# A change to a kernel

A Trainium2 kernel in raw Bass. Each change is traced through the code before it is run; then its result is given, and at the end why.

## The inputs

From the reference program:

~~~python
kernel_name = 'mk_recurrent_d1_jaxref_r2_96d178'
~~~

The reference program's inputs, by name, type and shape:

~~~text
L0_attn_x: float32 [8, 1024, 512]
L0_attn_local_qkv_w: float32 [512, 384]
L0_attn_sparse_qkv_w: float32 [512, 384]
L0_attn_memory_bank: float32 [64, 128]
L0_attn_memory_proj_w: float32 [512, 128]
L0_attn_mem_out_w: float32 [256, 128]
L0_attn_mem_out_b: float32 [128]
L0_attn_pred_in_w: float32 [512, 128]
L0_attn_pred_in_b: float32 [128]
L0_attn_pred1_w: float32 [128, 256]
L0_attn_pred1_b: float32 [256]
L0_attn_pred2_w: float32 [256, 128]
L0_attn_pred2_b: float32 [128]
L0_attn_warboss_w: float32 [512, 512]
L0_attn_warboss_b: float32 [512]
L0_ffn_w1: float32 [512, 2048]
L0_ffn_b1: float32 [2048]
L0_ffn_w2: float32 [2048, 512]
L0_ffn_b2: float32 [512]
~~~

## The kernel

This version passes the check below. Parts that the changes do not touch are left out, as marked.

~~~python
from contextlib import ExitStack
import concourse.bass as bass
from concourse import mybir
F32 = mybir.dt.float32
F32R = mybir.dt.float32r
I32 = mybir.dt.int32
ALU = mybir.AluOpType
ACT = mybir.ActivationFunctionType
AX_X = mybir.AxisListType.X
P = 128
B, S, D = 8, 1024, 512
HD, MEM = 128, 64
WIDTH = 2048
KT = D // P
HALF = 512
TILES = S // P
HTILES = HALF // P
CH = WIDTH // P
TOPK = max(1, int(S * 0.1))
ROUNDS = (TOPK + 7) // 8
ROUNDS_S = (TOPK // 2 + 7) // 8
SCALE = HD ** -0.5
EPS = 1e-5
# ... lines 24 to 30 stand in the diff
NJ = len(JOBS)
BANKS = 8
U_KS, U_KL, U_VL, U_VS = 0, 2, 4, 6
# ... lines 34 to 41 left out
def build(nc, x, w, out):
    xnT_d = nc.dram_tensor("xnT_scratch", [2 * B, P, KT, 2, HALF], F32)
    kv_d = nc.dram_tensor("kv_scratch", [B, P, 8, 2, HALF], F32)
    tile_d = nc.dram_tensor("tile_scratch", [B * TILES, P, 2, 4, P], F32)
    ffn_d = nc.dram_tensor("ffn_scratch", [CH, P, 2, 2, D], F32)
    with ExitStack() as outer:
        def sb(name, shape, dt):
            return outer.enter_context(nc.sbuf_tensor(name, shape, dt))
# ... lines 50 to 70 stand in the diff
        def sem(name):
            return ctx.enter_context(nc.semaphore(name))
        wp_hi = sb("wp_hi", [P, KT, 8 * P], F32R)
        wp_lo = sb("wp_lo", [P, KT, 8 * P], F32R)
        sm = sb("sm", [P, 7, P], F32)
        sm_hi = sb("sm_hi", [P, 7, P], F32R)
        sm_lo = sb("sm_lo", [P, 7, P], F32R)
        bkT = sb("bkT", [P, 2, MEM], F32)
        bkT_s = sb("bkT_s", [P, 2, 2, MEM], F32R)
# ... lines 80 to 87 stand in the diff
        b_mo = sb("b_mo", [P, 1], F32)
        xin = sb("xin1", [P, HTILES, D], F32)
        stats = sb("stats", [P, HTILES, 6], F32)
# ... lines 91 to 94 left out
        xn = sb("xn", [P, HTILES, D], F32)
# ... lines 96 to 105 left out
        mscore = sb("mscore", [P, HTILES, MEM], F32)
        einv = sb("einv", [P, HTILES], F32)
        we = sb("we", [P, HTILES, 2, MEM], F32)
# ... lines 109 to 112 left out
        ffn = sb("ffn", [P, 2, 2, D], F32R)
# ... lines 114 to 118 left out
        rows_in = sem("rows_in")
# ... lines 120 to 123 left out
        kv_l = sem("kv1_l")
        tiles_l = sem("tiles_l")
# ... lines 126 to 132 stand in the diff
        bkT_split = sem("bkT_split")
        bm_ps = sem("bm_ps")
# ... lines 135 to 169 left out
        with nc.Block() as block:
            @block.sync
            def _(sp):
# ... lines 173 to 176 left out
                for k in range(KT):
                    pairs = wp[:, k, 2 * P:8 * P].rearrange("p (i h n) -> p i h n", h=2, n=P)
                    for head, weights in enumerate((w["local_qkv_w"], w["sparse_qkv_w"])):
# ... lines 180 to 184 left out
                sp.dma_start(sm[:, 0:2, :], w["mem_out_w"].rearrange("(k p) n -> p k n", p=P)).then_inc(sm_in, 16)
                sp.dma_start(sm[:, 2:4, :], w["pred1_w"].rearrange("p (k n) -> p k n", k=2)).then_inc(sm_in, 16)
                sp.dma_start(sm[:, 4:6, :], w["pred2_w"].rearrange("(k p) n -> p k n", p=P)).then_inc(sm_in, 16)
                sp.dma_start(sm[0:MEM, 6, :], w["memory_bank"]).then_inc(sm_in, 16)
                sp.dma_start(b_pi[:, :], column("pred_in_b")).then_inc(sm_in, 16)
                sp.dma_start(b_p2[:, :], column("pred2_b")).then_inc(sm_in, 16)
                sp.dma_start(b_mo[:, :], column("mem_out_b")).then_inc(sm_in, 16)
# ... lines 192 to 200 stand in the diff
                sp.dma_start(xin[:, :, :], x[0, HALF:S, :].rearrange("(t p) d -> p t d", p=P)).then_inc(x_in, 16)
                def load_ffn(chunk):
# ... lines 203 to 209 left out
                def steps(b):
                    for hh in range(2):
                        n = 2 * b + hh
                        nb = (b + 1) & (B - 1)
# ... lines 214 to 218 left out
                        sp.dma_start(xnT_d[bass.ds(n, 1), :, :, :, :].rearrange("a p k s n -> p (a k s) n"),
                                     xnT[:, hh, :, :, :].bitcast(F32).rearrange("p k s n -> p (k s) n")).then_inc(xnT_st, 16)
                        def store_kv(first_slot):
                            own = slice(first_slot, first_slot + 2)
                            sp.dma_start(kv_d[bass.ds(b, 1), :, :, :, :]
# ... lines 224 to 228 left out
                        sp.dma_start(ffn_d[bass.ds(n, 1), :, :, :, :].rearrange("a p s i n -> p (a s i n)"),
                                     ffn[:, :, :, :].bitcast(F32).rearrange("p s i n -> p (s i n)")).then_inc(ffn_st, 16)
                        wait_alone(sp, tiles_l, 4 * n + 4, sp_passed)
                        sp.dma_start(tile_d[bass.ds(n * HTILES, HTILES), :, :, :, :]
# ... lines 233 to 236 left out
                        load_ffn((n + 1) & (CH - 1))
# ... lines 238 to 240 left out
                with sp.Fori(1, B) as b:
                    steps(b)
                sp.wait_ge(xnT_st, 16 * 2 * B)
                sp.wait_ge(kv_st, 16 * 4 * B)
                sp.wait_ge(tiles_st, 16 * 2 * B)
                sp.wait_ge(ffn_st, 16 * 2 * B)
# ... lines 247 to 266 stand in the diff
                                    (ww_lo[:, k - KT, :], ww[:, k - KT, :], ww_hi[:, k - KT, :]))
                    pool.tensor_tensor(lo_, src, hi.bitcast(F32), ALU.subtract).then_inc(w_split, 1)
                def left(value, hi, ready):
                    pool.tensor_tensor(value, value.bitcast(F32), hi.bitcast(F32), ALU.subtract).then_inc(ready, 1)
                def steps(b):
                    for hh in range(2):
                        n = 2 * b + hh
                        for name, slot in (("ql", T_QL), ("qs", T_QS), ("kl", "kl"), ("ks", "ks"), ("p2", T_PRED),
# ... lines 275 to 278 left out
                            elif name in ("v01", "v23"):
                                c = slice(2 * P * slot, 2 * P * (slot + 1))
# ... lines 281 to 287 left out
                with pool.Fori(1, B) as b:
                    steps(b)
            @block.scalar
            def _(act):
                act.wait_ge(mp_in, 32)
                for k in range(KT):
                    act.wait_ge(w_in[k], 32)
                    nc.scalar.activation(wp_hi[:, k, :], wp[:, k, :], ACT.Copy).then_inc(w_h, 1)
                act.wait_ge(sm_in, 16 * SM_LOADS)
                for k in range(KT):
                    act.wait_ge(job_done, k + 1)
                    nc.scalar.activation(xnT32[:, k, :], ps[:, k, :], ACT.Copy)
                    nc.scalar.activation(xnT[:, 0, k, HI, :], ps[:, k, :], ACT.Copy).then_inc(bank_read, 1)
                act.wait_ge(bkT_ps, 1)
                for j in range(2):
                    nc.scalar.activation(bkT[:, j, :], ps[:, BANKS - 1, 0:MEM], ACT.Copy)
                    last = nc.scalar.activation(bkT_s[:, 0, j, :], ps[:, BANKS - 1, 0:MEM], ACT.Copy)
                last.then_inc(bkT_out, 1)
                act.wait_ge(bm_ps, 1)
                nc.scalar.activation(bm[:, :], ps[:, BANKS - 1, 0:P], ACT.Copy)
                nc.scalar.activation(bm_hi[:, :], ps[:, BANKS - 1, 0:P], ACT.Copy).then_inc(bm_out, 1)
                act.wait_ge(ww_in, 16)
                for k in range(KT):
                    nc.scalar.activation(ww_hi[:, k, :], ww[:, k, :], ACT.Copy).then_inc(w_h, 1)
                def steps(b):
                    for hh in range(2):
                        n = 2 * b + hh
                        for name in JOBS:
# ... lines 316 to 375 left out
                            if name == "kl":
                                act.wait_ge(ffn_in, 32 * n + 32)
                                nc.scalar.activation(ffn[:, HI, :, :], ffn[:, LOW, :, :].bitcast(F32), ACT.Copy)\
                                    .then_inc(ffn_h, 1)
                steps(0)
                with act.Fori(1, B) as b:
                    steps(b)
            @block.vector
            def _(dve):
                def subtract(out, value, hi):
                    return nc.vector.tensor_tensor(out, value, hi.bitcast(F32), ALU.subtract)
                def layer_norm(n):
# ... lines 388 to 401 left out
                    link(nc.vector.tensor_scalar(var[:, :], mv[:, :, 1], EPS, None, ALU.add))
                    link(nc.vector.tensor_scalar(rstd[:, :].bitcast(I32), var[:, :].bitcast(I32),
                                                 -0.5, RSQRT_SEED, ALU.mult, ALU.add))
                    link(nc.vector.tensor_scalar(var[:, :], var[:, :], -0.5, None, ALU.mult))
                    for _ in range(NEWTON):
                        link(nc.vector.tensor_tensor(nt[:, :], rstd[:, :], rstd[:, :], ALU.mult))
                        link(nc.vector.tensor_tensor(nt[:, :], nt[:, :], var[:, :], ALU.mult))
                        link(nc.vector.scalar_tensor_tensor(out=rstd[:, :], in0=nt[:, :], scalar=1.5, in1=rstd[:, :],
                                                            op0=ALU.add, op1=ALU.mult))
                    for t in range(HTILES):
                        last = nc.vector.tensor_scalar(xn[:, t, :], xin[:, t, :], mv[:, t, 0:1],
                                                       rstd[:, t:t + 1], ALU.subtract, ALU.mult)
# ... lines 414 to 416 left out
                dve.wait_ge(consts, CONSTS)
                nc.vector.tensor_copy(sm_hi[:, :, :], sm[:, :, :]).then_inc(sm_split, 1)
                dve.wait_ge(sm_split, 1)
                subtract(sm_lo[:, :, :], sm[:, :, :], sm_hi[:, :, :]).then_inc(sm_split, 1)
                for k in range(KT):
                    dve.wait_ge(bank_read, k + 1)
                    subtract(xnT[:, 0, k, LOW, :], xnT32[:, k, :], xnT[:, 0, k, HI, :])\
                        .then_inc(xlo_ready, 1)
                dve.wait_ge(bkT_out, 1)
# ... lines 426 to 439 stand in the diff
                        n = 2 * b + hh
                        for name, slot in (("mp", XP), ("pi", PIN)):
                            dve.wait_ge(bank_read, done(n, name))
                            subtract(act_lo[:, slot, :], act32[:, slot, :], act_hi[:, slot, :]).then_inc(lo_ready, 1)
                        dve.wait_ge(job_done, done(n, "ms"))
                        part = ps[:, bank(hh, "ms"), :].rearrange("p (t i m) -> p t i m", i=2, m=MEM)
                        nc.vector.tensor_copy(mscore[:, :, :], part[:, :, 1, :]).then_inc(ms_step, 1)
                        dve.wait_ge(ms_step, 2 * n + 1)
                        nc.vector.tensor_tensor(mscore[:, :, :], mscore[:, :, :], part[:, :, 0, :], ALU.add)\
# ... lines 449 to 455 left out
                        for t in range(HTILES):
                            last = nc.vector.tensor_scalar(we[:, t, 1, :], we[:, t, 0, :], einv[:, t:t + 1], None,
                                                           ALU.mult)
# ... lines 459 to 464 left out
                        subtract(act_hi[MEM:P, WT, :], act32[MEM:P, WT % 2, :], act_hi[MEM:P, WT, :]).then_inc(lo_ready, 1)
                        dve.wait_ge(ghi_ready, n + 1)
                        subtract(gelu_lo[:, :, :], gelu[:, :, :], gelu_hi[:, :, :]).then_inc(lo_ready, 1)
                        for k in range(KT):
                            dve.wait_ge(bank_read, done(n, f"tr{k}"))
                            subtract(xnT[:, 1 - hh, k, LOW, :], xnT32[:, k, :], xnT[:, 1 - hh, k, HI, :]).then_inc(xlo_ready, 1)
                        layer_norm(n + 2)
                steps(0)
                with dve.Fori(1, B) as b:
                    steps(b)
            @block.tensor
            def _(pe):
                def transposes(k, bk):
                    for t in range(HTILES):
                        last = nc.tensor.transpose(ps[:, bk, t * P:(t + 1) * P], xn[:, t, k * P:(k + 1) * P],
                                                   ident[:, :])
                    return last
                pe.wait_ge(consts, CONSTS)
# ... lines 483 to 486 left out
                nc.tensor.transpose(ps[:, BANKS - 1, 0:MEM], sm[0:MEM, 6, :], ident[0:MEM, 0:MEM]).then_inc(bkT_ps, 1)
# ... lines 488 to 493 left out
                def steps(b):
                    for hh in range(2):
                        n = 2 * b + hh
                        for name in JOBS:
# ... lines 498 to 512 left out
                            elif name == "ms":
# ... lines 514 to 516 left out
                                for t in range(HTILES):
                                    c = slice(t * P, (t + 1) * P)
                                    nc.tensor.matmul(dst[:, 2 * t * MEM:2 * (t + 1) * MEM], act_hi[:, XP, c],
                                                     bkT_s[:, :, 0, :], start=True, stop=False)
                                    last = nc.tensor.matmul(dst[:, 2 * t * MEM:(2 * t + 1) * MEM], act_lo[:, XP, c],
                                                            bkT_s[:, 0, 0, :], start=False, stop=True)
                            elif name in ("p1a", "p1b"):
# ... lines 524 to 529 left out
                            elif name == "wt":
                                wait_alone(pe, wn_ready, n + 1, pe_passed)
                                for t in range(HTILES):
                                    last = nc.tensor.transpose(ps[:, bk, t * P:(t + 1) * P], we[:, t, :, :],
                                                               ident[:, :])
                            elif name == "p2":
# ... lines 536 to 539 left out
                            elif name == "mo":
# ... lines 541 to 546 left out
                                last = nc.tensor.matmul(dst, bm_lo[0:MEM, :], act_hi[0:MEM, WT, :], start=False,
                                                        stop=True)
                            elif name in ("v01", "v23"):
                                v = slice(VL * P, (VS + 1) * P)
                                for tt in range(2):
                                    t = 2 * int(name == "v23") + tt
                                    c = slice(t * P, (t + 1) * P)
# ... lines 554 to 559 left out
                                    pe.wait_ge(xn_ready, n + 2)
                                last = transposes(int(name[2]), bk)
                            last.then_inc(job_done, 1)
# ... lines 563 to 569 stand in the diff
    with ExitStack() as ctx:
        def sb(name, shape, dt):
            return ctx.enter_context(nc.sbuf_tensor(name, shape, dt))
        def sem(name):
            return ctx.enter_context(nc.semaphore(name))
# ... lines 575 to 577 left out
        ffn = sb("ffn2", [P, W_RING, 2, 2, D], F32R)
# ... lines 579 to 595 left out
        pT_s = sb("pT_s", [P, TILES, 2, P], F32R)
        at = sb("at", [P, 2, 2, P], F32)
        at_hi = sb("at_hi", [P, 2, P], F32R)
        at_lo = sb("at_lo", [P, 2, P], F32R)
# ... lines 600 to 605 stand in the diff
        acc = ctx.enter_context(nc.psum_tensor("acc", [P, HTILES, D], F32))
        ffn_in = [sem(f"ffn_in{j}") for j in range(W_RING)]
# ... lines 608 to 611 left out
        out_st = [sem(f"out_st{t}") for t in range(HTILES)]
# ... lines 613 to 616 left out
        f2_done = sem("f2_done")
        ffn_done = sem("ffn_done")
# ... lines 619 to 624 left out
        tanh_ready = sem("tanh_ready")
# ... lines 626 to 631 left out
        nml_ready = sem("nml_ready")
        masked = sem("masked")
# ... lines 634 to 645 stand in the diff
        with nc.Block() as block:
            @block.sync
            def _(sp):
                def load_ffn(C, c):
                    if not known_first(C, W_RING):
                        wait_alone(sp, f2_done, C - W_RING + 1, sp_passed)
                    sp.dma_start(ffn[:, c % W_RING, :, :, :].bitcast(F32).rearrange("p s i n -> p (s i n)"),
                                 ffn_d[c % CH, :, :, :, :].rearrange("p s i n -> p (s i n)"))\
                        .then_inc(ffn_in[c % W_RING], 16)
                def load_kv(unit, src):
                    sp.dma_start(kv[:, unit:unit + 2, :, :].bitcast(F32).rearrange("p u s n -> p (u s n)"),
                                 kv_d[bass.ds(src, 1), :, unit:unit + 2, :, :]
                                 .rearrange("a p u s n -> p (a u s n)")).then_inc(kv_in[unit], 16)
                def load_xn(h, parity, src):
                    if not known_first(h, 2):
                        wait_alone(sp, f1_done, CH * (h - 1), sp_passed)
                    for k in range(KT):
                        sp.dma_start(xnT[:, parity, k, :, :].bitcast(F32).rearrange("p s n -> p (s n)"),
                                     xnT_d[bass.ds(src, 1), :, k, :, :].rearrange("a p s n -> p (a s n)"))\
                            .then_inc(xnT_in[parity][k], 16)
                def load_tl(m, T, src):
                    if not known_first(m, TL_RING):
                        wait_alone(sp, mix_done, m - TL_RING + 1, sp_passed)
                    sp.dma_start(tl[:, T % TL_RING, :, :, :].bitcast(F32).rearrange("p i s n -> p (i s n)"),
                                 tile_d[bass.ds(src, 1), :, :, :, :].rearrange("a p i s n -> p (a i s n)"))\
# ... lines 671 to 681 left out
                def load_x(m, b, T):
                    if not known_first(m, 1):
# ... lines 684 to 686 left out
                def store(m, b, T):
                    wait_alone(sp, fin_ready, m + 1, sp_passed)
                    sp.dma_start(out[bass.ds(b, 1), T * P:(T + 1) * P, :].rearrange("a p n -> p (a n)"),
                                 gate[:, T % HTILES, :]).then_inc(out_st[T % HTILES], 16)
                def slots(b):
                    nb = (b + 1) & (B - 1)
                    for T in range(TILES):
# ... lines 694 to 707 left out
                        if not known_first(m, HTILES):
                            store(m - 4, b if T >= 4 else b - 1, (T - 4) % TILES)
                        if not known_first(m, HTILES - 1):
                            load_x(m - 3, b if T >= 3 else b - 1, (T - 3) % TILES)
                        load_ffn(C + 5, T * HC + 5)
                        if T == 0 and not known_first(b, 1):
                            wait_alone(sp, pv_done, 2 * m, sp_passed)
                            load_kv(U_VS, b)
                        if T == TILES - 1:
# ... lines 717 to 720 left out
                with sp.Fori(1, B) as b:
                    slots(b)
                for T in range(HTILES, TILES):
                    m = (B - 1) * TILES + T
                    store(m, B - 1, T)
                    if T < TILES - 1:
                        load_x(m + 1, B - 1, T + 1)
                for t in range(HTILES):
                    sp.wait_ge(out_st[t], 16 * 2 * B)
            @block.scalar
            def _(act):
                def sparse_scores(m, parity):
                    act.wait_ge(ss_done, m + 1)
                    if not known_first(m, 2):
                        act.wait_ge(masked, m - 1)
                    nc.scalar.activation(sc[:, parity, :], scores[:, :], ACT.Copy, scale=SCALE).then_inc(sc_ready, 1)
                def chunk(C, c):
                    act.wait_ge(f1_done, C + 1)
                    if not known_first(C, 2):
                        act.wait_ge(h_l, C - 1)
                        act.wait_ge(f2_done, C - 1)
                    bias = b1[:, c % CH:c % CH + 1]
                    nc.scalar.activation(h32[:, c % 2, :], hid[:, :], ACT.Relu, bias=bias)
                    nc.scalar.activation(h_hi[:, c % 2, :], hid[:, :], ACT.Relu, bias=bias).then_inc(h_h, 1)
                def transposed(i):
                    act.wait_ge(tr_done, i + 1)
                    for j in range(2):
                        if not known_first(i, 1):
                            act.wait_ge(pT_l, 2 * i - 1 + j)
                        c = slice(j * 512, (j + 1) * 512)
                        nc.scalar.activation(pT[:, j, :], scores[:, c], ACT.Copy)
                        nc.scalar.activation(pT_s[:, j * HTILES:(j + 1) * HTILES, 0, :],
                                             scores[:, c].rearrange("p (t n) -> p t n", n=P), ACT.Copy)\
                            .then_inc(pT_h, 1)
                def head_out(i, head):
# ... lines 756 to 767 stand in the diff
                def slots(b):
                    for T in range(TILES):
                        m, C, c = b * TILES + T, b * BC + T * HC, T * HC
                        h = 2 * b + T // HTILES
                        some = not known_first(m, 1)
                        sparse_scores(m, T % 2)
                        chunk(C, c)
                        if some:
# ... lines 776 to 789 stand in the diff
                        nc.scalar.activation(prob[:, 0, :], scores[:, :], ACT.Exp, bias=nml[:, :], scale=SCALE,
                                             accum_out=sums[:, 0:1]).then_inc(el_ready, 1)
                        act.wait_ge(invl_ready, m + 1)
                        nc.scalar.activation(prob[:, 0, :], prob[:, 0, :], ACT.Copy, scale=inv[:, 0:1])\
# ... lines 794 to 797 left out
                slots(0)
                with act.Fori(1, B) as b:
# ... lines 800 to 808 stand in the diff
                    return nc.gpsimd.tensor_tensor(out_, value, hi_.bitcast(F32), ALU.subtract).then_inc(ready, 1)
                def chunk(C, c):
                    pool.wait_ge(h_h, C + 1)
                    lo(h_lo[:, c % 2, :], h32[:, c % 2, :], h_hi[:, c % 2, :], h_l)
                def transposed(i):
                    for j in range(2):
                        pool.wait_ge(pT_h, 2 * i + j + 1)
                        half = slice(j * HTILES, (j + 1) * HTILES)
                        lo(pT_s[:, half, 1, :], pT[:, j, :].rearrange("p (t n) -> p t n", n=P), pT_s[:, half, 0, :], pT_l)
                def head_out(i, head):
# ... lines 819 to 821 left out
                    nc.gpsimd.tensor_tensor(at_lo[:, head, :], at[:, head, 0, :], at[:, head, 1, :], ALU.add)\
                        .then_inc(at_l, 1)
                def residual(m, T):
                    t = T % HTILES
                    pool.wait_ge(gate_ready, m + 1)
                    pool.wait_ge(mix_ready, m + 1)
                    nc.gpsimd.tensor_tensor(gate[:, t, :], gate[:, t, :], mixed[:, t, :], ALU.mult)\
# ... lines 829 to 831 left out
                    nc.gpsimd.tensor_tensor(gate[:, t, :], gate[:, t, :], xin[:, :], ALU.add)\
                        .then_inc(fin_ready, 1)
                def slots(b):
                    for T in range(TILES):
                        m, C, c = b * TILES + T, b * BC + T * HC, T * HC
                        some = not known_first(m, 1)
                        chunk(C, c)
                        if some:
                            head_out(2 * m - 2, 0)
                        if some:
                            transposed(2 * m - 1)
                        chunk(C + 1, c + 1)
                        if some:
                            head_out(2 * m - 1, 1)
                        if not known_first(m, HTILES):
# ... lines 847 to 851 left out
                with pool.Fori(1, B) as b:
                    slots(b)
                head_out(2 * B * TILES - 2, 0)
                last = (B - 1) * TILES
                residual(last + HTILES, HTILES)
                transposed(2 * B * TILES - 1)
                residual(last + HTILES + 1, HTILES + 1)
                head_out(2 * B * TILES - 1, 1)
                for T in range(HTILES + 2, TILES):
                    residual(last + T, T)
            @block.vector
            def _(dve):
                def apply_threshold(m, T):
                    dve.wait_ge(step, 1 + STEPS * (T + 1))
                    dve.wait_ge(es_ready, m + 1)
                    nc.vector.scalar_tensor_tensor(out=prob[:, 1, :], in0=sc[:, T % 2, :], scalar=kth[:, :],
                                                   in1=prob[:, 1, :], op0=ALU.is_ge, op1=ALU.mult,
# ... lines 869 to 880 stand in the diff
                        dve.wait_ge(prod_ready, m - HTILES + 1)
                    nc.vector.scalar_tensor_tensor(out=mixed[:, t, :], in0=o[:, :], scalar=0.5, in1=half_bias[:, :],
                                                   op0=ALU.mult, op1=ALU.add).then_inc(mix_ready, 1)
                def full_max(m):
# ... lines 885 to 887 left out
                    nc.vector.tensor_scalar(nml[:, :], mxl[:, :], -SCALE, None, ALU.mult).then_inc(nml_ready, 1)
# ... lines 889 to 891 left out
                def search(m, T, b):
                    done = [1 + STEPS * T]
                    r_max, r_inverse = (3, 4) if known_first(m, 1) else (R_MAX, R_INVERSE)
# ... lines 895 to 902 left out
                    for r in range(ROUNDS):
                        own = slice(8 * r, 8 * r + 8)
                        dve.wait_ge(step, l_step)
                        l_step = count(nc.vector.max(top_l[:, own], larger[:, :]))
                        if r < ROUNDS_S:
                            own_s = slice(1 + 8 * r, 9 + 8 * r)
                            dve.wait_ge(step, s_step)
# ... lines 910 to 917 stand in the diff
                            full_inverse(m)
                        if r < ROUNDS - 1:
# ... lines 920 to 925 left out
                        if r == 0:
                            nc.vector.tensor_scalar(nms[:, T % 2:T % 2 + 1], top_l[:, 0:1], -1.0, None, ALU.mult)\
# ... lines 928 to 930 left out
                    merged = count(nc.vector.tensor_tensor(ranked[:, :], top_l[:, TOPK - n:TOPK], top_s[:, ::-1],
                                                           ALU.min))
# ... lines 933 to 941 stand in the diff
                        if not known_first(m, 1):
                            apply_threshold(m - 1, (T - 1) % TILES)
                        if T == 0:
                            if not known_first(m, 1):
# ... lines 946 to 948 left out
                        search(m, T, b)
                slots(0)
# ... lines 951 to 957 stand in the diff
                def f1(C, c, h):
                    pe.wait_ge(ffn_in[c % W_RING], (16 // W_RING) * (C - c % W_RING) + 16)
                    if not known_first(C, 1):
                        pe.wait_ge(h_h, C)
                    r, parity = c % W_RING, (c // CH) % 2
                    for k in range(KT):
                        if c % CH == 0:
                            pe.wait_ge(xnT_in[parity][k], 8 * (h - parity) + 16)
                        n = slice(k * P, (k + 1) * P)
# ... lines 967 to 969 left out
                def f2(C, c, h):
                    pe.wait_ge(h_l, C + 1)
                    start = c % CH == 0
# ... lines 973 to 987 stand in the diff
                                       tl[:, r, LOW, slot, :], kv[:, unit + j, HI, :], kv[:, unit + j, LOW, :],
                                       True, True)
                    last.then_inc(done, 1)
                def transposes(i, head):
                    pe.wait_ge(pr_ready, i + 1)
                    for j in range(TILES):
                        last = nc.tensor.transpose(scores[:, j * P:(j + 1) * P], prob[:, head, j * P:(j + 1) * P],
                                                   ident[:, :])
                    last.then_inc(tr_done, 1)
                def head_out(i, unit):
                    for j in range(TILES):
                        if j % HTILES == 0:
                            pe.wait_ge(pT_l, 2 * i + 1 + j // HTILES)
                        u, c = unit + j // HTILES, slice((j % HTILES) * P, (j % HTILES + 1) * P)
                        if j == TILES - 1:
                            nc.tensor.matmul(o[:, 0:P], kv[:, u, LOW, c], pT_s[:, j, 0, :], start=False, stop=False)
                        last = nc.tensor.matmul(o[:, 0:2 * P], kv[:, u, HI, c], pT_s[:, j, :, :], start=j == 0,
                                                stop=j == TILES - 1)
                        if j < TILES - 1:
# ... lines 1007 to 1013 left out
                def mix(m, r):
                    pe.wait_ge(at_l, 2 * m + 2)
                    for j in range(2):
                        product(nc, o[:, :], at_hi[:, j, :], at_lo[:, j, :], ww_hi[:, j, :], ww_lo[:, j, :],
                                j == 0, False)
                    for j in (T_MEM, T_PRED):
                        last = product(nc, o[:, :], tl[:, r, HI, j, :], tl[:, r, LOW, j, :], ww_hi[:, j, :],
                                       ww_lo[:, j, :], False, j == T_PRED)
# ... lines 1022 to 1027 left out
                def slots(b):
                    for T in range(TILES):
                        m, C, c = b * TILES + T, b * BC + T * HC, T * HC
                        h, t = 2 * b + T // HTILES, T % HTILES
                        some = not known_first(m, 1)
                        if some:
# ... lines 1034 to 1098 left out
~~~

## The check

Each version is built for the chip and then run in the instruction-level simulator with its race detector on. The run must end, and the outputs must be finite and agree with the reference within bounds. A version can fail by a data race, a semaphore race, a deadlock, NaN or inf, wrong values, a read of memory that it has not written, or a refusal by the build. The simulator fills memory that was never written with NaN and refuses most reads of bytes that still belong to an earlier tile. The race detector takes semaphore waits and drains, with what follows from them, as order. Queue order serves between TensorE's matmuls and transposes, except in the row-tile case below; on another engine it does not order a compute instruction's write after an earlier compute instruction's read, whatever the distance. It also counts as data races, when nothing orders them, two engines on one PSUM bank and 32-partition quadrant, reads included; two matmuls from different row tiles of one tiling mode into one bank and quadrant; and two Pool instructions in which different Q7 cores both read or both write the same 16 partitions, the cores being counted from each operand's start partition. A wait on an engine's compute instruction covers its earlier compute instructions. Most reads of SBUF or PSUM bytes last written under another tensor's name are refused, padding included.

## Change 1, to the kernel above

~~~diff
--- before.py
+++ after.py
@@ -24,7 +24,6 @@
 LOWEST, HIGHEST = -3.0e38, 3.0e38
 RSQRT_SEED = float(0x5F3759DF)
 NEWTON = 3
-LO_ROW = 32
 MP, PI, QL, QS, KL, KS, VL, VS = range(8)
 JOBS = ["mp", "pi", "ql", "ms", "p1a", "p1b", "qs", "wt", "kl", "ks", "p2",
         "tr0", "tr1", "tr2", "tr3", "mo", "v01", "v23"]
@@ -50,21 +49,20 @@
         ident = sb("ident", [P, P], F32)
         ww_hi = sb("ww_hi", [P, KT, D], F32R)
         ww_lo = sb("ww_lo", [P, KT, D], F32R)
-        rows = sb("rows", [P, D], F32R)
-        pick = sb("pick", [P, P], F32R)
+        b2 = sb("b2", [P, D], F32)
         half_bias = sb("half_bias", [P, D], F32)
         b1 = sb("b1", [P, CH], F32)
-        stage1(nc, x, w, xnT_d, kv_d, tile_d, ffn_d, ident, ww_hi, ww_lo, rows, pick, half_bias, b1)
-        stage2(nc, x, xnT_d, kv_d, tile_d, ffn_d, ident, ww_hi, ww_lo, rows, pick, half_bias, b1, out)
+        stage1(nc, x, w, xnT_d, kv_d, tile_d, ffn_d, ident, ww_hi, ww_lo, b2, half_bias, b1)
+        stage2(nc, x, xnT_d, kv_d, tile_d, ffn_d, ident, ww_hi, ww_lo, b2, half_bias, b1, out)
 HI, LOW = 0, 1
 W1, W2 = 0, 1
-def stage1(nc, x, w, xnT_d, kv_d, tile_d, ffn_d, ident, ww_hi, ww_lo, rows, pick, half_bias, b1):
+def stage1(nc, x, w, xnT_d, kv_d, tile_d, ffn_d, ident, ww_hi, ww_lo, b2, half_bias, b1):
     XP, PIN, WT = range(3)
     LO = ["xp", "pin", "wt", "gelu"]
     KV_SLOT = {"ks": 0, "kl": 1}
     PER = 2 * NJ
     SM_LOADS = 9
-    CONSTS = 7
+    CONSTS = 3
     with ExitStack() as ctx:
         def sb(name, shape, dt):
             return ctx.enter_context(nc.sbuf_tensor(name, shape, dt))
@@ -80,8 +78,6 @@
         bm = sb("bm", [P, P], F32)
         bm_hi = sb("bm_hi", [P, P], F32R)
         bm_lo = sb("bm_lo", [P, P], F32R)
-        pick32 = sb("pick32", [P, P], F32)
-        rows32 = sb("rows32", [P, D], F32)
         b_pi = sb("b_pi", [P, 1], F32)
         b_p1 = sb("b_p1", [P, 2], F32)
         b_p2 = sb("b_p2", [P, 1], F32)
@@ -126,7 +122,6 @@
         consts = sem("consts")
         w_h = sem("w_h")
         w_split = sem("w_split")
-        rows_h = sem("rows_h")
         sm_split = sem("sm_split")
         bkT_ps = sem("bkT_ps")
         bkT_out = sem("bkT_out")
@@ -192,9 +187,7 @@
                 with nc.allow_non_contiguous_dma(reason="biases by column"):
                     sp.dma_start(b_p1[:, :], w["pred1_b"].rearrange("(k p) -> p k", p=P)).then_inc(sm_in, 16)
                     sp.dma_start(b1[:, :], w["b1"].rearrange("(k p) -> p k", p=P)).then_inc(sm_in, 16)
-                sp.wait_ge(consts, 1)
-                for row in (0, LO_ROW):
-                    sp.dma_start(rows32[row:row + 1, :], w["b2"].rearrange("(a n) -> a n", a=1)).then_inc(rows_in, 16)
+                sp.dma_start(b2[:, :], w["b2"].partition_broadcast(P)).then_inc(rows_in, 16)
                 sp.dma_start(half_bias[:, :], w["warboss_b"].partition_broadcast(P)).then_inc(rows_in, 16)
                 sp.dma_start(ww[:, :, :], w["warboss_w"].rearrange("(k p) n -> p k n", p=P)).then_inc(ww_in, 16)
                 sp.wait_ge(xn_ready, 1)
@@ -247,20 +240,12 @@
                 sp.wait_ge(ffn_in, 32 * (2 * B + 1))
             @block.gpsimd
             def _(pool):
-                pool.memset(rows32[:, :], 0.0).then_inc(consts, 1)
+                pool.memset(sm[MEM:P, 6, :], 0.0).then_inc(consts, 1)
                 pool.wait_ge(consts, 1)
-                pool.memset(sm[MEM:P, 6, :], 0.0).then_inc(consts, 1)
+                pool.memset(ident[:, :], 0.0).then_inc(consts, 1)
                 pool.wait_ge(consts, 2)
-                pool.memset(ident[:, :], 0.0).then_inc(consts, 1)
-                pool.wait_ge(consts, 3)
-                pool.memset(pick32[:, :], 0.0).then_inc(consts, 1)
-                pool.wait_ge(consts, 4)
                 pool.affine_select(out=ident[:, :], in_=ident[:, :], compare_op=ALU.not_equal, fill=1.0,
                                    base=0, pattern=[[-1, P]], channel_multiplier=1).then_inc(consts, 1)
-                for i, row in enumerate((0, LO_ROW)):
-                    pool.wait_ge(consts, 5 + i)
-                    pool.affine_select(out=pick32[:, :], in_=pick32[:, :], compare_op=ALU.not_equal, fill=1.0,
-                                       base=-row, pattern=[[0, P]], channel_multiplier=1).then_inc(consts, 1)
                 for k in range(2 * KT):
                     pool.wait_ge(w_h, k + 1)
                     lo_, src, hi = ((wp_lo[:, k, :], wp[:, k, :], wp_hi[:, k, :]) if k < KT else
@@ -426,14 +411,8 @@
                 subtract(bkT_s[:, 1, :, :], bkT[:, :, :], bkT_s[:, 0, :, :]).then_inc(bkT_split, 1)
                 dve.wait_ge(bm_out, 1)
                 subtract(bm_lo[:, :], bm[:, :], bm_hi[:, :]).then_inc(bm_split, 1)
-                dve.wait_ge(rows_in, 16 * 3)
-                dve.wait_ge(consts, CONSTS)
-                nc.vector.tensor_copy(pick[:, :], pick32[:, :])
+                dve.wait_ge(rows_in, 16 * 2)
                 nc.vector.tensor_scalar(half_bias[:, :], half_bias[:, :], 0.5, None, ALU.mult)
-                nc.vector.tensor_copy(rows[:, :], rows32[:, :]).then_inc(rows_h, 1)
-                dve.wait_ge(rows_h, 1)
-                lo_rows = slice(LO_ROW, 2 * LO_ROW)
-                subtract(rows[lo_rows, :], rows32[lo_rows, :], rows[lo_rows, :])
                 layer_norm(1)
                 def steps(b):
                     for hh in range(2):
@@ -563,7 +542,7 @@
                 steps(0)
                 with pe.Fori(1, B) as b:
                     steps(b)
-def stage2(nc, x, xnT_d, kv_d, tile_d, ffn_d, ident, ww_hi, ww_lo, rows, pick, half_bias, b1, out):
+def stage2(nc, x, xnT_d, kv_d, tile_d, ffn_d, ident, ww_hi, ww_lo, b2, half_bias, b1, out):
     HC = CH // HTILES
     BC = 2 * CH
     W_RING, TL_RING = 4, 4
@@ -600,6 +579,7 @@
         mixed = sb("mixed", [P, HTILES, D], F32)
         gate = sb("gate", [P, HTILES, D], F32)
         xin = sb("xin", [P, D], F32)
+        th = sb("th", [P, D], F32)
         scores = ctx.enter_context(nc.psum_tensor("scores", [P, S], F32))
         hid = ctx.enter_context(nc.psum_tensor("hid", [P, HALF], F32))
         o = ctx.enter_context(nc.psum_tensor("o", [P, D], F32))
@@ -634,12 +614,13 @@
         invs_ready = sem("invs_ready")
         invl_ready = sem("invl_ready")
         gate_ready = sem("gate_ready")
+        sum_ready = sem("sum_ready")
         mix_ready = sem("mix_ready")
         at_left = sem("at_left")
         prod_ready = sem("prod_ready")
         fin_ready = sem("fin_ready")
         sp_passed, dve_passed = sem("sp_passed"), sem("dve_passed")
-        R_GATES, R_MAX, R_INVERSE, R_MIX = 2, 4, 5, 10
+        R_SUMS, R_GATE, R_MAX, R_INVERSE, R_MIX = 2, 4, 4, 5, 10
         STEPS = 2 + (2 * ROUNDS - 1) + (2 * ROUNDS_S - 1) + 2
         def known_first(v, least):
             return isinstance(v, int) and v < least
@@ -756,12 +737,12 @@
                     act.wait_ge(pv_done, i + 1)
                     nc.scalar.activation(at[:, head, :, :], o[:, 0:2 * P].rearrange("p (i n) -> p i n", n=P), ACT.Copy)
                     nc.scalar.activation(at_hi[:, head, :], o[:, 0:P], ACT.Copy).then_inc(at_h, 1)
-                def gates(h):
-                    for t in range(HTILES):
-                        act.wait_ge(ffn_done, HTILES * h + t + 1)
-                        if not known_first(h, 1):
-                            act.wait_ge(out_st[t], 16 * h)
-                        nc.scalar.activation(gate[:, t, :], acc[:, t, :], ACT.Tanh, scale=0.5).then_inc(tanh_ready, 1)
+                def gates(m, t):
+                    act.wait_ge(sum_ready, m + 1)
+                    if not known_first(m, 1):
+                        act.wait_ge(gate_ready, m)
+                    nc.scalar.activation(th[:, :], gate[:, t, :], ACT.Tanh,
+                                         scale=0.5).then_inc(tanh_ready, 1)
                 def sparse_probabilities(m):
                     act.wait_ge(invs_ready, m + 1)
                     nc.scalar.activation(prob[:, 1, :], prob[:, 1, :], ACT.Copy, scale=inv[:, 1:2]).then_inc(pr_ready, 1)
@@ -776,14 +757,14 @@
                             head_out(2 * m - 2, 0)
                         if some:
                             sparse_probabilities(m - 1)
-                        if T % HTILES == 0 and some:
-                            gates(h - 1)
                         if some:
                             transposed(2 * m - 1)
                         chunk(C + 1, c + 1)
                         act.wait_ge(nms_ready, m + 1)
                         nc.scalar.activation(prob[:, 1, :], sc[:, T % 2, :], ACT.Exp, bias=nms[:, T % 2:T % 2 + 1])\
                             .then_inc(es_ready, 1)
+                        if not known_first(m, HTILES):
+                            gates(m - HTILES, T % HTILES)
                         if some:
                             head_out(2 * m - 1, 1)
                         act.wait_ge(nml_ready, m + 1)
@@ -800,9 +781,11 @@
                     slots(b)
                 head_out(2 * B * TILES - 2, 0)
                 sparse_probabilities(B * TILES - 1)
-                gates(2 * B - 1)
                 transposed(2 * B * TILES - 1)
+                gates(B * TILES - HTILES, 0)
                 head_out(2 * B * TILES - 1, 1)
+                for t in range(1, HTILES):
+                    gates(B * TILES - HTILES + t, t)
             @block.gpsimd
             def _(pool):
                 def lo(out_, value, hi_, ready):
@@ -869,12 +852,19 @@
                                                    accum_out=sums[:, 1:2]).then_inc(masked, 1)
                     dve.wait_ge(masked, m + 1)
                     nc.vector.reciprocal(inv[:, 1:2], sums[:, 1:2]).then_inc(invs_ready, 1)
-                def gates(h):
+                def sums_of_half(h):
                     for t in range(HTILES):
-                        dve.wait_ge(tanh_ready, HTILES * h + t + 1)
-                        nc.vector.scalar_tensor_tensor(out=gate[:, t, :], in0=gate[:, t, :], scalar=1.0,
-                                                       in1=acc[:, t, :], op0=ALU.add, op1=ALU.mult)\
-                            .then_inc(gate_ready, 1)
+                        if t < HTILES - 1:
+                            dve.wait_ge(ffn_done, (HTILES - 1) * h + t + 1)
+                        else:
+                            dve.wait_ge(f2_done, CH * (h + 1))
+                        if not known_first(h, 1):
+                            dve.wait_ge(out_st[t], 16 * h)
+                        nc.vector.tensor_tensor(gate[:, t, :], acc[:, t, :], b2[:, :], ALU.add).then_inc(sum_ready, 1)
+                def gates(m, t):
+                    dve.wait_ge(tanh_ready, m + 1)
+                    nc.vector.scalar_tensor_tensor(out=gate[:, t, :], in0=th[:, :], scalar=1.0, in1=gate[:, t, :],
+                                                   op0=ALU.add, op1=ALU.mult).then_inc(gate_ready, 1)
                 def mix(m, t):
                     dve.wait_ge(mix_done, m + 1)
                     if not known_first(m, HTILES):
@@ -910,8 +900,10 @@
                             s_step = count(nc.vector.max(top_s[:, own_s], smaller[:, :]))
                         if r == R_MIX and not known_first(m, 1):
                             mix(m - 1, (T - 1) % HTILES)
-                        if r == R_GATES:
-                            gates_of_half(m, T, b)
+                        if r == R_SUMS and T % HTILES == 0 and not known_first(m, 1):
+                            sums_of_half(2 * b + T // HTILES - 1)
+                        if r == R_GATE and not known_first(m, HTILES):
+                            gates(m - HTILES, T % HTILES)
                         if r == r_max:
                             full_max(m)
                         if r == r_inverse:
@@ -933,9 +925,6 @@
                     dve.wait_ge(step, merged)
                     count(nc.vector.tensor_reduce(kth[:, :], ranked[:, :], AX_X, ALU.max))
                     assert done[0] == 1 + STEPS * (T + 1)
-                def gates_of_half(m, T, b):
-                    if T % HTILES == 0 and not known_first(m, 1):
-                        gates(2 * b + T // HTILES - 1)
                 def slots(b):
                     for T in range(TILES):
                         m = b * TILES + T
@@ -951,7 +940,9 @@
                 with dve.Fori(1, B) as b:
                     slots(b)
                 apply_threshold(B * TILES - 1, TILES - 1)
-                gates(2 * B - 1)
+                sums_of_half(2 * B - 1)
+                for t in range(HTILES):
+                    gates((B - 1) * TILES + HTILES + t, t)
                 mix(B * TILES - 1, HTILES - 1)
             @block.tensor
             def _(pe):
@@ -973,15 +964,14 @@
                     r = c % W_RING
                     for t in range(HTILES):
                         if start and not known_first(C, 1):
-                            pe.wait_ge(gate_ready, HTILES * (h - 1) + t + 1)
+                            pe.wait_ge(sum_ready, HTILES * (h - 1) + t + 1)
                         last = product(nc, acc[:, t, :], h_hi[:, c % 2, t * P:(t + 1) * P],
                                        h_lo[:, c % 2, t * P:(t + 1) * P], ffn[:, r, HI, W2, :], ffn[:, r, LOW, W2, :],
-                                       start, False)
+                                       start, c % CH == CH - 1)
                         if t == HTILES - 1:
                             last.then_inc(f2_done, 1)
-                        if c % CH == CH - 1:
-                            nc.tensor.matmul(acc[:, t, :], pick[:, :], rows[:, :], start=False, stop=True)\
-                                .then_inc(ffn_done, 1)
+                        elif c % CH == CH - 1:
+                            last.then_inc(ffn_done, 1)
                 def head_scores(r, slot, unit, done):
                     for j in range(2):
                         last = product(nc, scores[:, j * 512:(j + 1) * 512], tl[:, r, HI, slot, :],
~~~

### Trace

1. Hunks in order.
 - `LO_ROW` goes. `rows`, `pick` become `b2` [P, D] F32, 2048 bytes per partition; both stage signatures follow.
 - `CONSTS` 7 to 3; `pick32`, `rows32`, `rows_h` go.
 - SP: `sp.wait_ge(consts, 1)` and two row DMAs become one broadcast DMA into `b2`.
 - Pool: the constants shrink to two memsets and one `affine_select`.
 - Vector, stage 1: `rows_in` wait 48 to 32; the pick and rows work goes.
 - Stage 2: new `th` [P, D], new `sum_ready`, new round constants.
 - ACT: `gates(m, t)` per tile into `th`, moved in slot and tail.
 - Vector: `sums_of_half(h)` reads `acc`, adds `b2`, writes `gate`; `gates(m, t)` multiplies.
 - PE `f2`: waits `sum_ready`, drops the bias matmul, changes `stop`, `ffn_done` on t 0 to 2 only.

2. Constants. Pool: `sm` memset makes `consts` 1, wait 1, `ident` memset makes 2, wait 2, `affine_select` makes 3. Vector and PE wait `CONSTS` = 3, so both see `ident` and the `sm` padding finished. The removed SP wait guarded the DMA into memset `rows32`; `b2` is never memset, and the `sm[0:MEM, 6, :]` load touches other partitions than the memset. No order goes missing.

3. Is `b2` filled before its first read? Its DMA and that of `half_bias` each add 16 to `rows_in`; the old 48 was two rows plus `half_bias`, the new total is 32, and `dve.wait_ge(rows_in, 16 * 2)` needs both in full. The reader in stage 2 is that same Vector engine. The broadcast form is the one `warboss_b` uses on a [D] vector, and all 128 partitions are written under the name `b2`.

4. Space in stage 2: `b2` replaces `rows` (2048 bytes), `pick` frees 512, `th` adds 2048, so growth is 1536 bytes per partition. Lines 575 to 595 are left out in part, so the total cannot be formed.

5. Counts of `ffn_done` and `f2_done`. In the last chunk of half h, t = 0, 1, 2 take the `elif` and t = 3 increments `f2_done`. Half 0: `ffn_done` 1, 2, 3; half 1: 4, 5, 6; the wait `(HTILES - 1) * h + t + 1` gives the same. For t = 3, `f2_done` reaches 16 after chunk 15, 32 after chunk 31, 256 after half 15; the wait is `CH * (h + 1)`. Each is attached to the matmul that `product` returns.

6. Do Vector and PE meet in a bank of `acc`? Each `acc[:, t, :]` is 512 fp32, one 2 KiB bank. While Vector reads t = 0, PE may write t = 1, another bank. The next half's first write to t waits `sum_ready` at `HTILES * (h - 1) + t + 1`: for h = 1, values 1 to 4, which the sums of half 0 produce in that order. ACT no longer reads `acc`. The product now carries `stop` on the last chunk, and `start` only on the first, so the accumulation group still closes.

7. Buffer `gate`. The sum writes `gate[:, t, :]`; ACT reads after `sum_ready >= m + 1`; Vector then reads and overwrites after `tanh_ready >= m + 1`, which follows ACT's read and, through it, the sum. Pool's residual waits `gate_ready >= m + 1`, still one per tile. The next half's sum waits `out_st[t] >= 16 * h`: half 1 needs 16, the store of half 0; half 15 needs 240. The store follows `fin_ready`, hence Pool's work. The first half skips by `known_first(h, 1)`, with h = 0 an int at b = 0, T = 4.

8. Buffer `th` has one slot. ACT for tile m waits `gate_ready >= m`, the Vector read of tile m-1; tile 0 skips. Vector reads after `tanh_ready`. Closed in both directions.

9. Loop trips. At slot 4: `sums_of_half(0)` at r = 2, then `gates(0, 0)` at r = 4; ACT also issues `gates(0, 0)`. Slot 5: tile 1. At b = 1, T = 0, m = 8: `sums_of_half(1)` and `gates(4, 0)`. The last looped slot, 63, does tile 59. The tails do 60 to 63. Both engines list every tile once.

10. Can a slot lock? At r = 2 Vector waits for PE's last chunk of the previous half. The old ACT `gates` waited for that same `ffn_done` before `transposed(2m-1)`, and old Vector sat at r = 2 until it came, so this asks for nothing later. The needed stores were issued in SP's earlier slots; for tile m-5 the residual runs in slot m-1, with Vector `gates(m-5)` at r = 4 of that slot.

11. At r = 4 Vector waits for ACT's tanh, which now stands behind `transposed(2m-1)`, `chunk(C + 1)` and the sparse `Exp`. The `Exp` needs `nms_ready`, given at r = 0; `chunk(C + 1)` needs `f1`; `transposed` needs `pr_ready`, fed by `apply_threshold` before the search. Could PE need something of r >= 4 first? `full_max` and `full_inverse` feed ACT's later local `Exp` and scaling, after `gates` in ACT's own order, and ACT already had `chunk(C + 1)` ahead of them. The chain runs forward. PE's slot order is left out, but ACT's printed order already imposed this.

12. Pool's `residual(m-4)` comes after `head_out(2m-1, 1)`, whose ACT half follows `gates`; by then `gate_ready` depends only on r = 4. SP's store in that slot waits on it, with `load_ffn(C + 5)` behind it; that load serves the next slot's second chunk, while `chunk(C + 1)` was loaded a slot earlier.

13. The tail. Pool: `head_out(126, 0)`, `residual(60)`, `transposed(127)`. Residual 60 needs `gate_ready` 61, so tanh 61. ACT places `gates(60, 0)` after `transposed(127)`, whose `pT_l` waits are 253 and 254, given by unit 126, not by Pool's own 127. So residual 60 goes, then Pool's `transposed(127)`, PE's output, ACT's `head_out(127, 1)`, and tiles 61 to 63. Residual 61 stands before Pool's `head_out(127, 1)` and needs tanh 62, whose predecessor `head_out(127, 1)` on ACT depends on Pool work already issued. Vector's `mix(63)` comes after its gates, and only residual 63 needs it. No cycle.

14. Values and operands. Old: (1 + tanh((acc)/2)) * acc with the bias inside `acc`; new: the same with `acc + b2` held in `gate`. `mixed` keeps the 0.5 factor. The sum takes one PSUM input and one SBUF input; the product takes two SBUF inputs from partition 0, one quadrant. The Trainium skill's PSUM page allows at most one PSUM tensor input per VectorE instruction, which the sum respects.

15. Lost side orders: PE's old `gate_ready` wait carried ACT progress, but only at the first chunk of a half; other slots had to be ordered by their own waits, so none of the recurring accesses rested on it.

16. Weighing. No printed line breaks. The riskiest new access is the Vector read of `acc[:, 3, :]`, closed by `dve.wait_ge(f2_done, CH * (h + 1))`; next is the tail cycle, closed by ACT's `gates(B * TILES - HTILES, 0)` before `head_out`. What remains is left-out order and the unseen space total. The forecast is a pass.

Verdict before the run: it passes the check (chance of passing: 85 in 100).

### Result

The version passed the check. It also gave the right result on a Trainium2 chip.

## Why change 1 passed

A near version failed with a data race:

~~~text
RaceCondition: Serialization hazard (Pool instruction with Q7 core 0 writing SBUF partitions 64-79 then Pool instruction with Q7 core 4 writing SBUF partitions 64-79): the earlier instruction is Pool instruction #5 and engine Pool is only synchronized with Pool instructions through #4 when the current instruction issues; two Q7 cores both reading, or both writing, the same 16 SBUF partitions at the same time can corrupt data and hang the Pool engine (seen on trn2 hardware). Make the Pool engine wait for the earlier instruction's completion before it issues the current one.
Earlier instruction:
[cut]
~~~

From that version to this one (the hunks that bear on the fault; 11 others are left out):

~~~diff
--- before.py
+++ after.py
@@ -242,4 +242,5 @@
             def _(pool):
                 pool.memset(sm[MEM:P, 6, :], 0.0).then_inc(consts, 1)
+                pool.wait_ge(consts, 1)
                 pool.memset(ident[:, :], 0.0).then_inc(consts, 1)
                 pool.wait_ge(consts, 2)
~~~

A place easily broken is the constant setup on Pool. `pool.memset(sm[MEM:P, 6, :], 0.0)` starts at partition 64, so Q7 core 0 writes partitions 64-79. `pool.memset(ident[:, :], 0.0)` starts at partition 0, so core 4 writes those same partitions. The buffers differ; the overlap is in the partitions that the cores serve.

`pool.wait_ge(consts, 1)` between the two keeps them apart. The near version lacked only that wait there, and its message names this shape exactly: core 0, then core 4, both writing partitions 64-79, with Pool synchronized only through #4 when #5 must be finished. The part of the message shown gives no buffer names, but the restored wait and these start partitions fit it.

The deciding rule is the check's and the message's: two different Q7 cores both reading, or both writing, the same 16 partitions need a completion wait or an explicit drain between the instructions. The Trainium skill's GPSIMD page agrees that consecutive Pool instructions are no barrier between cores.

The kernel before the change held the same memset pair apart with `pool.wait_ge(consts, 2)`. After it, `consts` reaches 1 from the `sm` memset, so the wait became 1. The gate path also holds: `sum_ready`, `tanh_ready` and `gate_ready` order the uses of `gate` and `th` among ACT, Vector and Pool, and `fin_ready` and `out_st` order the store of `gate` and its reuse. The near version on a chip was not run.

The trace in hindsight. The forecast was right. Step 2 lists "wait 1" between the memsets and so walks past the deciding line, but it only counts semaphore values: it never says that the start partitions 64 and 0 put cores 0 and 4 on partitions 64-79. Steps 5 to 9 close the new `gate`, `th` and `acc` accesses soundly, and step 13 the tail. Steps 10 and 12 rest on the unprinted Pool slot lines that place the residual, step 11 on PE's unprinted slot order, and step 4 on an unformed space total. The pass settles the build's space and the absence of a deadlock in that run.

To carry over. When Pool setup instructions are removed or renumbered, recheck each neighbouring Pool pair whose operands start at different partitions: work out which Q7 core serves each 16 partitions and, where different cores both read or both write them, find the completion wait or explicit drain between them, even if the buffers differ.
